# A change to a kernel

A Trainium2 kernel in Tile for eight cores. Each change is traced through the code before it is run; then its result is given, and at the end why.

## The inputs

From the reference program:

~~~python
kernel_name = 'mk_macaron_d2_jaxref_r4_cdb059'
~~~

The reference program's inputs, by name, type and shape, before any split over the cores:

~~~text
L0_attn_emb: bfloat16 [8, 512, 256]
L0_attn_W1: bfloat16 [256, 256]
L0_attn_W2: bfloat16 [256, 256]
L0_attn_W3: bfloat16 [256, 256]
L0_attn_Wo: bfloat16 [256, 256]
L0_ffn_gate_w: bfloat16 [2, 256]
L0_ffn_w1: bfloat16 [2, 256, 1024]
L0_ffn_b1: bfloat16 [2, 1024]
L0_ffn_w2: bfloat16 [2, 1024, 256]
L0_ffn_b2: bfloat16 [2, 256]
L0_ffn_sw1: bfloat16 [256, 1024]
L0_ffn_sb1: bfloat16 [1024]
L0_ffn_sw2: bfloat16 [1024, 256]
L0_ffn_sb2: bfloat16 [256]
L1_attn_Wq: bfloat16 [256, 1024]
L1_attn_Wk: bfloat16 [256, 256]
L1_attn_Wv: bfloat16 [256, 256]
L1_attn_Wo: bfloat16 [1024, 256]
L1_ffn_w_gate: bfloat16 [704, 256]
L1_ffn_w_up: bfloat16 [704, 256]
L1_ffn_w_down: bfloat16 [256, 704]
~~~

## The kernel

This version passes the check below.

~~~python
import math
import numpy as np
import ml_dtypes
import concourse.bass as bass
import concourse.tile as tile
from concourse import mybir
BF = mybir.dt.bfloat16
F32 = mybir.dt.float32
U16 = mybir.dt.uint16
U32 = mybir.dt.uint32
ALU = mybir.AluOpType
ACTF = mybir.ActivationFunctionType
AX = mybir.AxisListType
ALL = ("core_a", "core_b", "hbm")
def input_shard_spec():
    return {
        "L0_attn_emb": (ALL, None, None),
        "L1_ffn_w_down": (ALL, None),
    }
def _consts():
    ident = np.eye(128, dtype=np.float32)
    r0 = np.zeros((128, 128), np.float32)
    for i in range(0, 128, 2):
        r0[i + 1, i] = -1.0
        r0[i, i + 1] = 1.0
    r1 = np.zeros((128, 128), np.float32)
    for h in range(0, 128, 64):
        for i in range(32):
            r1[h + i + 32, h + i] = -1.0
            r1[h + i, h + i + 32] = 1.0
    mats = np.concatenate([ident, r0, r1], axis=1).astype(ml_dtypes.bfloat16)
    inv0 = (1.0 / 10000.0 ** (np.arange(0, 32, 2, dtype=np.float32) / np.float32(32))).astype(np.float32)
    t0 = (np.arange(64)[None, :] * 8 + np.arange(8)[:, None]).astype(np.float32)
    f0 = np.repeat(inv0, 2)[:, None, None] * t0[None]
    f0 = np.tile(f0.reshape(32, 512), (4, 1)).astype(np.float32)
    inv1 = (1.0 / 10000.0 ** (np.arange(0, 64, 2, dtype=np.float32) / np.float32(64))).astype(np.float32)
    f1 = np.concatenate([inv1, inv1])[:, None] * np.arange(512, dtype=np.float32)[None]
    f1 = np.tile(f1, (2, 1)).astype(np.float32)
    tabs = np.concatenate([np.cos(f0), np.sin(f0), np.cos(f1), np.sin(f1)], axis=1).astype(np.float32)
    return mats, tabs
class K:
    pass
def kernel(tc: tile.TileContext, ins: dict, outs: list) -> None:
    nc = tc.nc
    from contextlib import ExitStack
    with ExitStack() as ctx:
        _build(ctx, tc, nc, ins, outs)
def _build(ctx, tc, nc, ins, outs):
    P = 128
    out = outs[0]
    cst = ctx.enter_context(tc.tile_pool(name="cst", bufs=1))
    wk = ctx.enter_context(tc.tile_pool(name="wk", bufs=2))
    sm = ctx.enter_context(tc.tile_pool(name="sm", bufs=4))
    ps = ctx.enter_context(tc.psum_pool(name="ps", bufs=1))
    def big():
        return ps.tile([P, 2, 512], F32, name="big", tag="big", bufs=2)
    def acc():
        return ps.tile([P, 512], F32, name="acc", tag="acc", bufs=3)
    def trp(cols):
        return ps.tile([P, cols], BF, name="trp", tag="tr", bufs=1)
    mats_np, tabs_np = _consts()
    mats_d = nc.inline_tensor(mats_np, name="c_mats")
    tabs_d = nc.inline_tensor(tabs_np, name="c_tabs")
    pid = nc.sync.partition_id()
    xb16 = cst.tile([P, 4, 256], BF, name="xb16")
    nc.sync.dma_start(xb16[:], ins["L0_attn_emb"][0, :, :].rearrange("(t p) e -> p t e", p=P))
    mats = cst.tile([P, 384], BF, name="mats")
    nc.scalar.dma_start(mats[:], mats_d[:, :])
    ident = mats[:, 0:128]
    gw = cst.tile([P, 2, 256], BF, name="gw")
    nc.scalar.dma_start(gw[:], ins["L0_ffn_gate_w"][:, :].partition_broadcast(P))
    bias_r = cst.tile([24, 128], BF, name="bias_r")
    nc.sync.dma_start(bias_r[0:16, :], ins["L0_ffn_b1"][:, :].rearrange("e (j p) -> (e j) p", p=P))
    nc.sync.dma_start(bias_r[16:24, :], ins["L0_ffn_sb1"][:].rearrange("(j p) -> j p", p=P))
    w1 = []
    w2 = []
    for e in range(3):
        a = cst.tile([P, 2, 1024], BF, name=f"w1_{e}")
        b = cst.tile([P, 8, 256], BF, name=f"w2_{e}")
        src1 = ins["L0_ffn_sw1"][:, :] if e == 2 else ins["L0_ffn_w1"][e, :, :]
        src2 = ins["L0_ffn_sw2"][:, :] if e == 2 else ins["L0_ffn_w2"][e, :, :]
        w1.append((a, src1))
        w2.append((b, src2))
    for e in (2, 0, 1):
        nc.sync.dma_start(w1[e][0][:], w1[e][1].rearrange("(k p) n -> p k n", p=P))
        nc.sync.dma_start(w2[e][0][:], w2[e][1].rearrange("(j p) n -> p j n", p=P))
    w1 = [a for a, _ in w1]
    w2 = [a for a, _ in w2]
    b2b = cst.tile([P, 3, 256], BF, name="b2b")
    nc.scalar.dma_start(b2b[:, 0:2, :], ins["L0_ffn_b2"][:, :].partition_broadcast(P))
    nc.scalar.dma_start(b2b[:, 2, :], ins["L0_ffn_sb2"][:].partition_broadcast(P))
    gu_raw = cst.tile([88, 2, 256], BF, name="gu_raw")
    for i, nm in enumerate(("L1_ffn_w_gate", "L1_ffn_w_up")):
        v = ins[nm][:, :].rearrange("(b j) k -> j b k", j=16)
        for jj in range(2):
            nc.sync.dma_start(
                gu_raw[jj * 44 : (jj + 1) * 44, i, :], v[bass.ds(pid * 2 + jj, 1), :, :].rearrange("o b k -> (o b) k")
            )
    dn_raw = cst.tile([32, 704], BF, name="dn_raw")
    nc.sync.dma_start(dn_raw[:], ins["L1_ffn_w_down"][:, :])
    tabs = cst.tile([P, 4, 512], F32, name="tabs")
    nc.sync.dma_start(tabs[:], tabs_d[:, :].rearrange("p (a f) -> p a f", a=4))
    wa_raw = cst.tile([P, 4, 2, 256], BF, name="wa_raw")
    for i, nm in enumerate(("L0_attn_W1", "L0_attn_W2", "L0_attn_W3", "L0_attn_Wo")):
        nc.sync.dma_start(wa_raw[:, i, :, :], ins[nm][:, :].rearrange("(m p) e -> p m e", p=P))
    wq_raw = cst.tile([P, 2, 1024], BF, name="wq_raw")
    nc.sync.dma_start(wq_raw[:], ins["L1_attn_Wq"][:, :].rearrange("(k p) n -> p k n", p=P))
    wkv = cst.tile([P, 2, 2, 256], BF, name="wkv")
    nc.sync.dma_start(wkv[:, :, 0, :], ins["L1_attn_Wk"][:, :].rearrange("(k p) n -> p k n", p=P))
    nc.sync.dma_start(wkv[:, :, 1, :], ins["L1_attn_Wv"][:, :].rearrange("(k p) n -> p k n", p=P))
    wo1 = cst.tile([P, 8, 256], BF, name="wo1")
    nc.sync.dma_start(wo1[:], ins["L1_attn_Wo"][:, :].rearrange("(c p) n -> p c n", p=P))
    X = [cst.tile([P, 256], F32, name=f"X{t}") for t in range(4)]
    for t in range(4):
        nc.gpsimd.tensor_copy(X[t][:], xb16[:, t, :])
    mhalf = cst.tile([P, 2], F32, name="mhalf")
    nc.gpsimd.memset(mhalf[:], -0.5)
    gd = cst.tile([P, 256], F32, name="gd")
    nc.vector.tensor_sub(gd[:], gw[:, 1, :], gw[:, 0, :])
    bt = trp(32)
    nc.tensor.transpose(bt[:, 0:24], bias_r[:], ident[0:24, 0:24])
    bias = cst.tile([P, 24], F32, name="bias")
    nc.vector.tensor_copy(bias[:], bt[:, 0:24])
    wq = cst.tile([P, 2, 1024], BF, name="wq")
    wo_pm = cst.tile([P, 2, 256], BF, name="wo_pm")
    b2h = cst.tile([P, 256], F32, name="b2h")
    nc.gpsimd.tensor_add(b2h[:], b2b[:, 0, :], b2b[:, 1, :])
    nc.gpsimd.tensor_add(b2h[:], b2h[:], b2b[:, 2, :])
    nc.gpsimd.tensor_scalar(b2h[:], b2h[:], 0.5, None, ALU.mult)
    def ln_stats(t):
        st = sm.tile([P, 6], F32, name="st")
        nc.vector.bn_stats(st[:], X[t][:])
        mv = sm.tile([P, 2], F32, name="mv")
        nc.vector.bn_aggr(mv[:], st[:])
        ve = sm.tile([P, 1], F32, name="ve")
        nc.gpsimd.tensor_scalar(ve[:], mv[:, 1:2], 1e-5, None, ALU.add)
        rs = sm.tile([P, 1], F32, name="rs")
        nc.gpsimd.tensor_tensor(rs[:], ve[:], mhalf[:, 0:1], ALU.pow)
        return mv, rs
    def normed(t, dst, mv, rs):
        nc.vector.tensor_scalar(dst, X[t][:], mv[:, 0:1], rs[:], ALU.subtract, ALU.mult)
    flip = [0]
    def evac(dst, src):
        flip[0] ^= 1
        if flip[0]:
            nc.vector.tensor_copy(dst, src)
        else:
            nc.scalar.copy(dst, src)
    def ffn0(hf):
        xT = wk.tile([P, 3, 2, 256], BF, name="xT")
        xpre = []
        for q in range(2):
            t = 2 * hf + q
            mv, rs = ln_stats(t)
            xn = wk.tile([P, 3, 256], BF, name="xn3")
            normed(t, xn[:, 2, :], mv, rs)
            junk = wk.tile([P, 256], F32, name="junk")
            g = sm.tile([P, 1], F32, name="g")
            nc.vector.scalar_tensor_tensor(
                junk[:], X[t][:], mv[:, 0:1], gd[:], ALU.subtract, ALU.mult, accum_out=g[:]
            )
            m1 = sm.tile([P, 1], F32, name="m1")
            nc.vector.tensor_scalar(m1[:], g[:], 0.0, None, ALU.is_gt)
            nc.vector.tensor_scalar(xn[:, 1, :], xn[:, 2, :], m1[:], None, ALU.mult)
            nc.vector.tensor_sub(xn[:, 0, :], xn[:, 2, :], xn[:, 1, :])
            tp = trp(768)
            for e in (2, 0, 1):
                for k in range(2):
                    nc.tensor.transpose(
                        tp[:, (e * 2 + k) * 128 : (e * 2 + k + 1) * 128], xn[:, e, k * 128 : (k + 1) * 128], ident
                    )
            evac(xT[:, :, :, q * 128 : (q + 1) * 128], tp[:].rearrange("p (e k t) -> p e k t", e=3, k=2))
            xp = wk.tile([P, 256], F32, name="xp", bufs=4)
            nc.gpsimd.tensor_add(xp[:], X[t][:], b2h[:])
            xpre.append(xp)
        yield
        ac = [acc(), acc()]
        todo = []
        def second(item):
            n, e, j, hT = item
            for q in range(2):
                nc.tensor.matmul(
                    ac[q][:, 0:256],
                    lhsT=hT[:, q * 128 : (q + 1) * 128],
                    rhs=w2[e][:, j, :],
                    start=(n == 0),
                    stop=(n == 23),
                )
        n = 0
        for e in (2, 0, 1):
            for jp in range(4):
                hp = big()
                for ji in range(2):
                    j = jp * 2 + ji
                    for k in range(2):
                        nc.tensor.matmul(
                            hp[:, ji, 0:256],
                            lhsT=w1[e][:, k, j * 128 : (j + 1) * 128],
                            rhs=xT[:, e, k, :],
                            start=(k == 0),
                            stop=(k == 1),
                        )
                    hT = wk.tile([P, 256], BF, name="hT", bufs=8)
                    bc = bias[:, e * 8 + j : e * 8 + j + 1]
                    if ji == 0:
                        nc.scalar.activation(hT[:], hp[:, ji, 0:256], ACTF.Relu, bias=bc)
                    else:
                        nc.vector.tensor_scalar(hT[:], hp[:, ji, 0:256], bc, 0.0, ALU.add, ALU.max)
                    todo.append((n, e, j, hT))
                    n += 1
                    if len(todo) > 3:
                        second(todo.pop(0))
                    yield
        while todo:
            second(todo.pop(0))
        for q in range(2):
            t = 2 * hf + q
            nc.vector.scalar_tensor_tensor(X[t][:], ac[q][:, 0:256], 0.5, xpre[q][:], ALU.mult, ALU.add)
        yield
    waT = cst.tile([P, 3, 2, 256], BF, name="waT")
    woT = cst.tile([P, 2, 256], BF, name="woT")
    def attn0_weights():
        for m in range(2):
            nc.gpsimd.tensor_copy(
                wo_pm[:, m, :].rearrange("p (q s) -> p q s", q=8),
                wa_raw[:, 3, m, :].rearrange("p (s q) -> p q s", q=8),
            )
        for k in range(2):
            for cp in range(2):
                nc.gpsimd.tensor_copy(
                    wq[:, k, cp * 512 : (cp + 1) * 512].rearrange("p (g e d) -> p g e d", g=4, e=2),
                    wq_raw[:, k, cp * 512 : (cp + 1) * 512].rearrange("p (e g d) -> p g e d", e=2, g=4),
                )
        for i in range(3):
            tp = trp(512)
            for m in range(2):
                for k in range(2):
                    nc.tensor.transpose(
                        tp[:, k * 256 + m * 128 : k * 256 + (m + 1) * 128],
                        wa_raw[:, i, m, k * 128 : (k + 1) * 128],
                        ident,
                    )
            evac(waT[:, i, :, :], tp[:].rearrange("p (k n) -> p k n", k=2))
        tp = trp(512)
        for m in range(2):
            for kc in range(2):
                nc.tensor.transpose(
                    tp[:, kc * 256 + m * 128 : kc * 256 + (m + 1) * 128],
                    wo_pm[:, m, kc * 128 : (kc + 1) * 128],
                    ident,
                )
        evac(woT[:], tp[:].rearrange("p (k n) -> p k n", k=2))
    o0 = cst.tile([P, 2, 2, 256], BF, name="o0")
    def attn0(hh):
        xT = wk.tile([P, 2, 256], BF, name="xTa")
        for q in range(2):
            t = 2 * hh + q
            mv, rs = ln_stats(t)
            xn = wk.tile([P, 256], BF, name="xn1")
            normed(t, xn[:], mv, rs)
            tp = trp(256)
            for k in range(2):
                nc.tensor.transpose(tp[:, k * 128 : (k + 1) * 128], xn[:, k * 128 : (k + 1) * 128], ident)
            evac(xT[:, :, q * 128 : (q + 1) * 128], tp[:].rearrange("p (k t) -> p k t", k=2))
            yield
        qk = big()
        for w in range(2):
            for pb in range(8):
                for g in range(4):
                    for k in range(2):
                        nc.tensor.matmul(
                            qk[32 * g : 32 * g + 32, w, pb * 64 : (pb + 1) * 64],
                            lhsT=waT[:, w, k, pb * 32 : (pb + 1) * 32],
                            rhs=xT[:, k, g * 64 : (g + 1) * 64],
                            start=(k == 0),
                            stop=(k == 1),
                            tile_position=(0, 32 * g),
                        )
                yield
        A = wk.tile([P, 2, 512], BF, name="A0", tag="A")
        B = wk.tile([P, 2, 512], BF, name="B0", tag="B")
        for w in range(2):
            nc.vector.tensor_mul(A[:, w, :], qk[:, w, :], tabs[:, 0, :])
            nc.vector.tensor_mul(B[:, w, :], qk[:, w, :], tabs[:, 1, :])
        rp = big()
        for w in range(2):
            nc.tensor.matmul(rp[:, w, :], lhsT=ident, rhs=A[:, w, :], start=True, stop=False)
            nc.tensor.matmul(rp[:, w, :], lhsT=mats[:, 128:256], rhs=B[:, w, :], start=False, stop=True)
        qkT = wk.tile([P, 2, 512], BF, name="qkT0")
        nc.scalar.copy(
            qkT[:, 0, :].rearrange("p (u b s) -> p b u s", u=2, b=8), rp[:, 0, :].rearrange("p (b u s) -> p b u s", b=8, u=2)
        )
        nc.vector.tensor_copy(qkT[:, 1, :], rp[:, 1, :])
        yield
        vp = acc()
        for g in range(4):
            for o in range(2):
                for k in range(2):
                    nc.tensor.matmul(
                        vp[64 * o : 64 * o + 64, g * 128 : (g + 1) * 128],
                        lhsT=xT[:, k, g * 64 : (g + 1) * 64],
                        rhs=waT[:, 2, k, :].rearrange("p (kt o d) -> p o kt d", o=2, d=32)[:, o, :, :],
                        start=(k == 0),
                        stop=(k == 1),
                    )
        v0 = wk.tile([P, 4, 4, 33], BF, name="v0")
        nc.gpsimd.memset(v0[:], 1.0)
        nc.vector.tensor_copy(v0[:, :, :, 0:32], vp[:].rearrange("p (g kt d) -> p g kt d", g=4, kt=4))
        yield
        ac = [acc(), acc()]
        for pr in range(2):
            ex = wk.tile([P, 4, 2, 512], BF, name="ex", tag="ex")
            for kt in range(4):
                sp = big()
                for gi in range(2):
                    g = 2 * pr + gi
                    nc.tensor.matmul(
                        sp[:, gi, :],
                        lhsT=qkT[32 * g : 32 * g + 32, 1, kt * 128 : (kt + 1) * 128],
                        rhs=qkT[32 * g : 32 * g + 32, 0, :],
                        start=True,
                        stop=True,
                    )
                nc.scalar.activation(ex[:, kt, :, :], sp[:], ACTF.Exp, scale=1.0 / math.sqrt(8.0))
                yield
            for gi in range(2):
                g = 2 * pr + gi
                for u in range(2):
                    for kc in range(2):
                        for kt in range(4):
                            nc.tensor.matmul(
                                ac[u][:, (kc * 4 + g) * 33 : (kc * 4 + g + 1) * 33],
                                lhsT=ex[:, kt, gi, (u * 2 + kc) * 128 : (u * 2 + kc + 1) * 128],
                                rhs=v0[:, g, kt, :],
                                start=(kt == 0),
                                stop=(kt == 3),
                            )
                yield
        for u in range(2):
            av = ac[u][:, 0:264].rearrange("p (kc g d) -> p kc g d", kc=2, g=4)
            rd = sm.tile([P, 2, 4, 1], F32, name="rd0")
            nc.vector.reciprocal(rd[:], av[:, :, :, 32:33])
            nc.vector.tensor_mul(
                o0[:, u, :, hh * 128 : (hh + 1) * 128].rearrange("p kc (g d) -> p kc g d", g=4),
                av[:, :, :, 0:32],
                rd[:].to_broadcast([P, 2, 4, 32]),
            )
        yield
    def attn0_out():
        for u in range(2):
            for st in range(2):
                t = u * 2 + st
                f = acc()
                for kc in range(2):
                    nc.tensor.matmul(
                        f[:, 0:256],
                        lhsT=woT[:, kc, st * 128 : (st + 1) * 128],
                        rhs=o0[:, u, kc, :],
                        start=(kc == 0),
                        stop=(kc == 1),
                    )
                nc.vector.tensor_add(X[t][:], X[t][:], f[:, 0:256])
    def quant_w(dst, src, rows, nb):
        n = nb * 16
        am = sm.tile([P, 44], F32, name="am_w", bufs=2)
        nc.vector.tensor_reduce(am[0:rows, 0:nb], src, axis=AX.X, op=ALU.max, apply_absolute_value=True)
        sc = sm.tile([P, 44], F32, name="sc_w", bufs=2)
        nc.vector.tensor_scalar(sc[0:rows, 0:nb], am[0:rows, 0:nb], 1.0 / 6.0, 1e-12, ALU.mult, ALU.max)
        iv = sm.tile([P, 44], F32, name="iv_w", bufs=2)
        nc.vector.reciprocal(iv[0:rows, 0:nb], sc[0:rows, 0:nb])
        nc.vector.tensor_scalar(iv[0:rows, 0:nb], iv[0:rows, 0:nb], 1.0 - 2.0**-22, None, ALU.mult)
        v = wk.tile([P, 704], F32, name="v_w", bufs=1)
        C = wk.tile([P, 704], F32, name="C_w", bufs=1)
        vv = v[0:rows, 0:n].rearrange("p (b j) -> p b j", j=16)
        cv = C[0:rows, 0:n].rearrange("p (b j) -> p b j", j=16)
        nc.vector.tensor_mul(vv, src, iv[0:rows, 0:nb].unsqueeze(2).to_broadcast([rows, nb, 16]))
        nc.vector.tensor_scalar(
            C[0:rows, 0:n].bitcast(U32), v[0:rows, 0:n].bitcast(U32), 0x7F800000, 0x00400000, ALU.bitwise_and, ALU.bitwise_or
        )
        nc.vector.tensor_scalar(C[0:rows, 0:n], C[0:rows, 0:n], 2.0**22, 1.5 * 2.0**22, ALU.mult, ALU.max)
        nc.vector.tensor_add(v[0:rows, 0:n], v[0:rows, 0:n], C[0:rows, 0:n])
        nc.vector.tensor_sub(v[0:rows, 0:n], v[0:rows, 0:n], C[0:rows, 0:n])
        nc.vector.tensor_mul(dst, vv, sc[0:rows, 0:nb].unsqueeze(2).to_broadcast([rows, nb, 16]))
    def quant_a(dst, src, nb):
        n = nb * 16
        am = sm.tile([P, 44], F32, name="am")
        nc.vector.tensor_reduce(
            am[:, 0:nb], src.rearrange("p j b -> p b j"), axis=AX.X, op=ALU.max, apply_absolute_value=True
        )
        sc = sm.tile([P, 44], F32, name="sc")
        nc.vector.tensor_scalar(sc[:, 0:nb], am[:, 0:nb], 1.0 / 6.0, 1e-12, ALU.mult, ALU.max)
        s16 = sm.tile([P, 44], BF, name="s16")
        nc.vector.tensor_copy(s16[:, 0:nb], sc[:, 0:nb])
        i16 = sm.tile([P, 44], BF, name="i16")
        with nc.allow_low_precision("bf16 reciprocal of the block scale"):
            nc.vector.reciprocal(i16[:, 0:nb], sc[:, 0:nb])
        v = wk.tile([P, 704], BF, name="v_a")
        C = wk.tile([P, 704], BF, name="C_a")
        r = wk.tile([P, 704], BF, name="r_a")
        def jb(x):
            return x[:, 0:n].rearrange("p (j b) -> p j b", j=16)
        def bc(x):
            return x[:, 0:nb].unsqueeze(1).to_broadcast([P, 16, nb])
        nc.vector.tensor_mul(jb(v), src, bc(i16))
        nc.vector.tensor_scalar(C[:, 0:n].bitcast(U16), v[:, 0:n].bitcast(U16), 0x7F80, 0x0040, ALU.bitwise_and, ALU.bitwise_or)
        nc.vector.tensor_scalar(C[:, 0:n], C[:, 0:n], 64.0, 96.0, ALU.mult, ALU.max)
        nc.vector.tensor_add(r[:, 0:n], v[:, 0:n], C[:, 0:n])
        nc.vector.tensor_sub(r[:, 0:n], r[:, 0:n], C[:, 0:n])
        nc.vector.tensor_mul(dst, jb(r), bc(s16))
    NG = 544
    mine = cst.tile([P, NG], BF, name="mine")
    G = cst.tile([P, 8, NG], BF, name="G")
    def fp4_weights():
        nc.gpsimd.memset(mine[:], 0.0)
        guq = cst.tile([88, 2, 256], BF, name="guq")
        for i in range(2):
            quant_w(
                guq[:, i, :].rearrange("p (j b) -> p b j", j=16),
                gu_raw[:, i, :].rearrange("p (b j) -> p b j", j=16),
                88,
                16,
            )
        dnq = cst.tile([32, 704], BF, name="dnq")
        quant_w(
            dnq[:, :].rearrange("p (j b) -> p b j", j=16),
            dn_raw[:, :].rearrange("p (b j) -> p b j", j=16),
            32,
            44,
        )
        tp = trp(544)
        for i in range(2):
            for k in range(2):
                o = i * 176 + k * 88
                nc.tensor.transpose(tp[:, o : o + 88], guq[:, i, k * 128 : (k + 1) * 128], ident[0:88, 0:88])
        for c in range(6):
            w = 128 if c < 5 else 64
            o = 352 + c * 32
            nc.tensor.transpose(tp[0:w, o : o + 32], dnq[:, c * 128 : c * 128 + w], ident[0:32, 0:32])
        nc.vector.tensor_copy(mine[:, 0:512], tp[:, 0:512])
        nc.vector.tensor_copy(mine[0:64, 512:544], tp[0:64, 512:544])
        with tc.collective(replica_groups=[list(range(8))], shared_outs=[G[:]], sems=1) as cc:
            (recv,) = cc.sems
            inc = cc.remote_dma_broadcast_einops(G[:], mine[:], remote_sem=recv, repeat="R p f -> S p R f")
            cc.wait_inc(recv, inc, acquire=[G[:]])
    def ffn1(t, dst):
        mv, rs = ln_stats(t)
        xn = wk.tile([P, 256], BF, name="xn4", tag="xn1")
        nc.vector.tensor_scalar(
            xn[:].rearrange("p (j b) -> p b j", j=16),
            X[t][:].rearrange("p (b j) -> p b j", j=16),
            mv[:, 0:1],
            rs[:],
            ALU.subtract,
            ALU.mult,
        )
        xq = wk.tile([P, 256], BF, name="xq")
        quant_a(xq[:].rearrange("p (j b) -> p j b", j=16), xn[:].rearrange("p (j b) -> p j b", j=16), 16)
        tp = trp(256)
        for k in range(2):
            nc.tensor.transpose(tp[:, k * 128 : (k + 1) * 128], xq[:, k * 128 : (k + 1) * 128], ident)
        yield
        xqT = wk.tile([P, 2, 128], BF, name="xqT")
        nc.scalar.copy(xqT[:], tp[:].rearrange("p (k t) -> p k t", k=2))
        yield
        h = wk.tile([P, 2, 352], BF, name="h1")
        for hv in range(2):
            gu = big()
            for i in range(2):
                for k in range(2):
                    nc.tensor.matmul(
                        gu[:, i, 0:352],
                        lhsT=xqT[:, k, :],
                        rhs=G[:, hv * 4 : hv * 4 + 4, i * 176 + k * 88 : i * 176 + (k + 1) * 88],
                        start=(k == 0),
                        stop=(k == 1),
                    )
            th = wk.tile([P, 352], BF, name="th")
            nc.scalar.activation(th[:], gu[:, 0, 0:352], ACTF.Tanh, scale=0.5)
            s = wk.tile([P, 352], BF, name="sg")
            nc.vector.scalar_tensor_tensor(s[:], th[:], 1.0, gu[:, 0, 0:352], ALU.add, ALU.mult)
            nc.vector.tensor_mul(h[:, hv, :], s[:], gu[:, 1, 0:352])
            yield
        hq = wk.tile([P, 704], BF, name="hq")
        quant_a(hq[:].rearrange("p (j b) -> p j b", j=16), h[:].rearrange("p a (j b) -> p (a j) b", j=8), 44)
        yield
        tp = trp(768)
        for c in range(6):
            w = 128 if c < 5 else 64
            nc.tensor.transpose(tp[0:w, c * 128 : (c + 1) * 128], hq[:, c * 128 : c * 128 + w], ident)
        hT = wk.tile([P, 6, 128], BF, name="hqT")
        nc.scalar.copy(hT[:, 0:5, :], tp[:, 0:640].rearrange("p (c t) -> p c t", c=5))
        nc.scalar.copy(hT[0:64, 5, :], tp[0:64, 640:768])
        a = acc()
        for c in range(6):
            w = 128 if c < 5 else 64
            nc.tensor.matmul(
                a[:, 0:256],
                lhsT=hT[0:w, c, :],
                rhs=G[0:w, :, 352 + c * 32 : 352 + (c + 1) * 32],
                start=(c == 0),
                stop=(c == 5),
            )
        nc.vector.scalar_tensor_tensor(dst, a[:, 0:256], 0.25, X[t][:], ALU.mult, ALU.add)
        yield
    xT1 = cst.tile([P, 2, 512], BF, name="xT1")
    qT = cst.tile([P, 8, 512], BF, name="qT")
    kT = cst.tile([P, 2, 512], BF, name="kT")
    v1 = cst.tile([P, 4, 4, 65], BF, name="v1")
    def attn1_pre(hf):
        if hf == 0:
            nc.gpsimd.memset(v1[:], 1.0)
        ts = slice(hf * 256, hf * 256 + 256)
        for q in range(2):
            t = 2 * hf + q
            mv, rs = ln_stats(t)
            xn = wk.tile([P, 256], BF, name="xn1")
            normed(t, xn[:], mv, rs)
            tp = trp(256)
            for k in range(2):
                nc.tensor.transpose(tp[:, k * 128 : (k + 1) * 128], xn[:, k * 128 : (k + 1) * 128], ident)
            evac(xT1[:, :, t * 128 : (t + 1) * 128], tp[:].rearrange("p (k t) -> p k t", k=2))
            yield
        todo = []
        def second(item):
            i, A, B = item
            rp = acc()
            nc.tensor.matmul(rp[:], lhsT=ident, rhs=A[:], start=True, stop=False)
            nc.tensor.matmul(rp[:], lhsT=mats[:, 256:384], rhs=B[:], start=False, stop=True)
            dst = kT[:, :, ts] if i == 0 else qT[:, 2 * (i - 1) : 2 * i, ts]
            nc.scalar.copy(dst, rp[:].rearrange("p (m t) -> p m t", m=2))
        for i in range(5):
            qp = acc()
            for m in range(2):
                for k in range(2):
                    if i == 0:
                        lt = wkv[:, k, 0, m * 128 : (m + 1) * 128]
                    else:
                        mm = (i - 1) * 2 + m
                        lt = wq[:, k, mm * 128 : (mm + 1) * 128]
                    nc.tensor.matmul(
                        qp[:, m * 256 : (m + 1) * 256], lhsT=lt, rhs=xT1[:, k, ts], start=(k == 0), stop=(k == 1)
                    )
            A = wk.tile([P, 2, 256], BF, name="A1", tag="A")
            B = wk.tile([P, 2, 256], BF, name="B1", tag="B")
            qv = qp[:].rearrange("p (m t) -> p m t", m=2)
            nc.vector.tensor_mul(A[:], qv, tabs[:, 2, ts].unsqueeze(1).to_broadcast([P, 2, 256]))
            nc.vector.tensor_mul(B[:], qv, tabs[:, 3, ts].unsqueeze(1).to_broadcast([P, 2, 256]))
            todo.append((i, A, B))
            if len(todo) > 1:
                second(todo.pop(0))
            yield
        while todo:
            second(todo.pop(0))
        for q in range(2):
            t = 2 * hf + q
            vp = acc()
            for k in range(2):
                nc.tensor.matmul(
                    vp[:, 0:256],
                    lhsT=xT1[:, k, t * 128 : (t + 1) * 128],
                    rhs=wkv[:, k, 1, :],
                    start=(k == 0),
                    stop=(k == 1),
                )
            nc.vector.tensor_copy(v1[:, t, :, 0:64], vp[:, 0:256].rearrange("p (c d) -> p c d", c=4))
            yield
    def attn1(qt):
        o = wk.tile([P, 1024], BF, name="o1")
        todo = []
        def av(item):
            cp, ex = item
            for e in range(2):
                c = 2 * cp + e
                ac = acc()
                for g in range(4):
                    for kt in range(4):
                        nc.tensor.matmul(
                            ac[:, g * 65 : (g + 1) * 65],
                            lhsT=ex[:, kt, e, g * 128 : (g + 1) * 128],
                            rhs=v1[:, kt, c, :],
                            start=(kt == 0),
                            stop=(kt == 3),
                        )
                a = ac[:, 0:260].rearrange("p (g d) -> p g d", g=4)
                rd = sm.tile([P, 4, 1], F32, name="rd1")
                nc.vector.reciprocal(rd[:], a[:, :, 64:65])
                nc.vector.tensor_mul(
                    o[:, c * 256 : (c + 1) * 256].rearrange("p (g d) -> p g d", g=4),
                    a[:, :, 0:64],
                    rd[:].to_broadcast([P, 4, 64]),
                )
        for cp in range(2):
            ex = wk.tile([P, 4, 2, 512], BF, name="ex1", tag="ex")
            for kt in range(4):
                sp = big()
                for e in range(2):
                    nc.tensor.matmul(
                        sp[:, e, :],
                        lhsT=kT[64 * e : 64 * e + 64, cp, kt * 128 : (kt + 1) * 128],
                        rhs=qT[64 * e : 64 * e + 64, cp * 4 : cp * 4 + 4, qt * 128 : (qt + 1) * 128],
                        start=True,
                        stop=True,
                    )
                nc.scalar.activation(ex[:, kt, :, :], sp[:], ACTF.Exp, scale=0.125)
                yield
            todo.append((cp, ex))
            if len(todo) > 1:
                av(todo.pop(0))
                yield
        av(todo.pop(0))
        yield
        tp = trp(1024)
        for c in range(8):
            nc.tensor.transpose(tp[:, c * 128 : (c + 1) * 128], o[:, c * 128 : (c + 1) * 128], ident)
        oT = wk.tile([P, 8, 128], BF, name="oT")
        nc.vector.tensor_copy(oT[:], tp[:].rearrange("p (c t) -> p c t", c=8))
        f = acc()
        for c in range(8):
            nc.tensor.matmul(f[:, 0:256], lhsT=oT[:, c, :], rhs=wo1[:, c, :], start=(c == 0), stop=(c == 7))
        nc.vector.tensor_add(X[qt][:], X[qt][:], f[:, 0:256])
        yield
    def run(*gens):
        gens = [iter(g) for g in gens]
        while gens:
            for g in list(gens):
                try:
                    next(g)
                except StopIteration:
                    gens.remove(g)
    def chain(*gens):
        for g in gens:
            yield from g
    def send(t):
        with tc.collective(replica_groups=[list(range(8))], shared_outs=[every[t][:]], sems=1) as cc:
            (recv,) = cc.sems
            inc = cc.remote_dma_broadcast_einops(every[t][:], Y[t][:], remote_sem=recv, repeat="R p f -> S p R f")
            cc.wait_inc(recv, inc, acquire=[every[t][:]])
        nc.sync.dma_start(out[:, t * 128 : (t + 1) * 128, :].rearrange("r p f -> p r f"), every[t][:])
        yield
    every = [cst.tile([P, 8, 256], BF, name=f"every{t}", tag=f"every{t % 2}") for t in range(4)]
    Y = [cst.tile([P, 256], BF, name=f"Y{t}") for t in range(4)]
    run(ffn0(0))
    attn0_weights()
    run(attn0(0), ffn0(1))
    fp4_weights()
    run(attn0(1))
    attn0_out()
    run(ffn0(0))
    run(chain(ffn1(0, X[0][:]), ffn1(1, X[1][:])), ffn0(1))
    run(chain(ffn1(2, X[2][:]), ffn1(3, X[3][:])), attn1_pre(0))
    run(attn1_pre(1))
    run(attn1(0))
    for t in range(1, 4):
        run(chain(ffn1(t - 1, Y[t - 1][:]), send(t - 1)), attn1(t))
    run(chain(ffn1(3, Y[3][:]), send(3)))
~~~

## The check

Each version is built for the chip and then run in the instruction-level simulator with its race detector on. The run must end, and the outputs must be finite and agree with the reference within bounds. A version can fail by a data race, a semaphore race, a deadlock, NaN or inf, wrong values, a read of memory that it has not written, or a refusal by the build. The simulator fills memory that was never written with NaN and refuses most reads of bytes that still belong to an earlier tile. Tile gives a tile its slot at its first write; tiles of one tag take their slots in the order in which the code first writes them, while other ready work may be reordered; a deadlock over slots is found when the kernel is built. The race detector takes semaphore waits and drains, with what follows from them, as order. Queue order serves between TensorE's matmuls and transposes, except in the row-tile case below; on another engine it does not order a compute instruction's write after an earlier compute instruction's read, whatever the distance. It also counts as data races, when nothing orders them, two engines on one PSUM bank and 32-partition quadrant, reads included; two matmuls from different row tiles of one tiling mode into one bank and quadrant; and two Pool instructions in which different Q7 cores both read or both write the same 16 partitions, the cores being counted from each operand's start partition. A wait on an engine's compute instruction covers its earlier compute instructions. Most reads of SBUF or PSUM bytes last written under another tensor's name are refused, padding included.

## Change 1, to the kernel above

~~~diff
--- before.py
+++ after.py
@@ -8,6 +8,7 @@
 F32 = mybir.dt.float32
 U16 = mybir.dt.uint16
 U32 = mybir.dt.uint32
+I32 = mybir.dt.int32
 ALU = mybir.AluOpType
 ACTF = mybir.ActivationFunctionType
 AX = mybir.AxisListType
@@ -146,6 +147,44 @@
             nc.vector.tensor_copy(dst, src)
         else:
             nc.scalar.copy(dst, src)
+    den = cst.tile([P, 96], F32, name="den")
+    flags = cst.tile([P, 8, 2], BF, name="flags")
+    ones = cst.tile([P, 128], BF, name="ones")
+    nc.gpsimd.memset(ones[:], 1.0)
+    def guard_send():
+        lo = sm.tile([P, 96], F32, name="lo", bufs=1)
+        nc.vector.tensor_scalar(lo[:], den[:], 1e-30, None, ALU.is_gt)
+        ok = sm.tile([P, 96], BF, name="okb", bufs=1)
+        nc.vector.scalar_tensor_tensor(ok[:], den[:], 1e30, lo[:], ALU.is_lt, ALU.mult)
+        okm = sm.tile([P, 1], F32, name="okm", bufs=1)
+        nc.vector.tensor_reduce(okm[:], ok[:], axis=AX.X, op=ALU.min)
+        bad = sm.tile([P, 2], BF, name="bad", bufs=1)
+        nc.vector.tensor_scalar(bad[:], okm[:].to_broadcast([P, 2]), -1.0, 1.0, ALU.mult, ALU.add)
+        a = acc()
+        nc.tensor.matmul(a[:, 0:2], lhsT=ones[:], rhs=bad[:], start=True, stop=True)
+        fl = sm.tile([P, 2], BF, name="fl", bufs=1)
+        nc.vector.tensor_copy(fl[:], a[:, 0:2])
+        with tc.collective(replica_groups=[list(range(8))], shared_outs=[flags[:]], sems=1) as cc:
+            (recv,) = cc.sems
+            inc = cc.remote_dma_broadcast_einops(flags[:], fl[:], remote_sem=recv, repeat="R p f -> S p R f")
+            cc.wait_inc(recv, inc, acquire=[flags[:]])
+    def guard_value():
+        m = sm.tile([1, 1], I32, name="anybad", bufs=1)
+        nc.vector.tensor_reduce(m[:], flags[0:1, :, :], axis=AX.XY, op=ALU.max)
+        return nc.values_load(m[0:1, 0:1], min_val=0, max_val=128)
+    def true_max_exp(dst, lhsT, rhs, scale):
+        sp = big()
+        nc.tensor.matmul(sp[:, 0, :], lhsT=lhsT, rhs=rhs, start=True, stop=True)
+        mx = sm.tile([P, 1], F32, name="mx")
+        nc.vector.tensor_reduce(mx[:], sp[:, 0, :], axis=AX.X, op=ALU.max)
+        nm = sm.tile([P, 1], F32, name="nm")
+        nc.vector.tensor_scalar(nm[:], mx[:], -scale, None, ALU.mult)
+        e = wk.tile([P, 512], BF, name="esafe", tag="A")
+        nc.scalar.activation(e[:], sp[:, 0, :], ACTF.Exp, bias=nm[:], scale=scale)
+        tp = trp(512)
+        for kt in range(4):
+            nc.tensor.transpose(tp[:, kt * 128 : (kt + 1) * 128], e[:, kt * 128 : (kt + 1) * 128], ident)
+        nc.scalar.copy(dst, tp[:].rearrange("p (k q) -> p k q", k=4))
     def ffn0(hf):
         xT = wk.tile([P, 3, 2, 256], BF, name="xT")
         xpre = []
@@ -251,7 +290,7 @@
                 )
         evac(woT[:], tp[:].rearrange("p (k n) -> p k n", k=2))
     o0 = cst.tile([P, 2, 2, 256], BF, name="o0")
-    def attn0(hh):
+    def attn0(hh, safe=False):
         xT = wk.tile([P, 2, 256], BF, name="xTa")
         for q in range(2):
             t = 2 * hh + q
@@ -310,7 +349,17 @@
         ac = [acc(), acc()]
         for pr in range(2):
             ex = wk.tile([P, 4, 2, 512], BF, name="ex", tag="ex")
-            for kt in range(4):
+            if safe:
+                for gi in range(2):
+                    g = 2 * pr + gi
+                    for c in range(4):
+                        true_max_exp(
+                            ex[:, :, gi, c * 128 : (c + 1) * 128],
+                            qkT[32 * g : 32 * g + 32, 0, c * 128 : (c + 1) * 128],
+                            qkT[32 * g : 32 * g + 32, 1, :],
+                            1.0 / math.sqrt(8.0),
+                        )
+            for kt in range(0 if safe else 4):
                 sp = big()
                 for gi in range(2):
                     g = 2 * pr + gi
@@ -338,12 +387,13 @@
                 yield
         for u in range(2):
             av = ac[u][:, 0:264].rearrange("p (kc g d) -> p kc g d", kc=2, g=4)
-            rd = sm.tile([P, 2, 4, 1], F32, name="rd0")
-            nc.vector.reciprocal(rd[:], av[:, :, :, 32:33])
+            o = (hh * 2 + u) * 8
+            rd = den[:, o : o + 8].rearrange("p (kc g d) -> p kc g d", kc=2, d=1)
+            nc.vector.reciprocal(rd, av[:, :, :, 32:33])
             nc.vector.tensor_mul(
                 o0[:, u, :, hh * 128 : (hh + 1) * 128].rearrange("p kc (g d) -> p kc g d", g=4),
                 av[:, :, :, 0:32],
-                rd[:].to_broadcast([P, 2, 4, 32]),
+                rd.to_broadcast([P, 2, 4, 32]),
             )
         yield
     def attn0_out():
@@ -564,7 +614,7 @@
                 )
             nc.vector.tensor_copy(v1[:, t, :, 0:64], vp[:, 0:256].rearrange("p (c d) -> p c d", c=4))
             yield
-    def attn1(qt):
+    def attn1(qt, safe=False):
         o = wk.tile([P, 1024], BF, name="o1")
         todo = []
         def av(item):
@@ -582,16 +632,26 @@
                             stop=(kt == 3),
                         )
                 a = ac[:, 0:260].rearrange("p (g d) -> p g d", g=4)
-                rd = sm.tile([P, 4, 1], F32, name="rd1")
-                nc.vector.reciprocal(rd[:], a[:, :, 64:65])
+                s0 = 32 + qt * 16 + c * 4
+                rd = den[:, s0 : s0 + 4].unsqueeze(2)
+                nc.vector.reciprocal(rd, a[:, :, 64:65])
                 nc.vector.tensor_mul(
                     o[:, c * 256 : (c + 1) * 256].rearrange("p (g d) -> p g d", g=4),
                     a[:, :, 0:64],
-                    rd[:].to_broadcast([P, 4, 64]),
+                    rd.to_broadcast([P, 4, 64]),
                 )
         for cp in range(2):
             ex = wk.tile([P, 4, 2, 512], BF, name="ex1", tag="ex")
-            for kt in range(4):
+            if safe:
+                for e in range(2):
+                    for g in range(4):
+                        true_max_exp(
+                            ex[:, :, e, g * 128 : (g + 1) * 128],
+                            qT[64 * e : 64 * e + 64, cp * 4 + g, qt * 128 : (qt + 1) * 128],
+                            kT[64 * e : 64 * e + 64, cp, :],
+                            0.125,
+                        )
+            for kt in range(0 if safe else 4):
                 sp = big()
                 for e in range(2):
                     nc.tensor.matmul(
@@ -652,4 +712,15 @@
     run(attn1(0))
     for t in range(1, 4):
         run(chain(ffn1(t - 1, Y[t - 1][:]), send(t - 1)), attn1(t))
+    guard_send()
     run(chain(ffn1(3, Y[3][:]), send(3)))
+    anybad = guard_value()
+    with tc.If(anybad != 0):
+        for t in range(4):
+            nc.gpsimd.tensor_copy(X[t][:], xb16[:, t, :])
+        run(chain(ffn0(0), ffn0(1), attn0(0, True), attn0(1, True)))
+        attn0_out()
+        run(chain(ffn0(0), ffn0(1)))
+        run(chain(*[ffn1(t, X[t][:]) for t in range(4)], attn1_pre(0), attn1_pre(1)))
+        for t in range(4):
+            run(chain(attn1(t, True), ffn1(t, Y[t][:]), send(t)))
~~~

### Trace

1. The diff, hunk by hunk.
- Hunk 1 adds `I32`.
- Hunk 2 adds the cst tiles `den` (384 B), `flags` (32 B) and `ones` (256 B), plus `guard_send`, `guard_value` and `true_max_exp`. These touch new `sm` tags, one `acc` slot, `big`, `tr` and wk tag "A".
- Hunk 3 gives `attn0` a `safe` argument.
- Hunk 4 adds the safe path filling `ex`.
- Hunk 5 replaces `rd0` by `den[:, o : o + 8]`.
- Hunks 6 and 7 do the same for `attn1`, with `den[:, s0 : s0 + 4]` and a safe path.
- Hunk 8 calls `guard_send()` before the last send, loads `anybad`, and adds a `tc.If` that recomputes everything and calls `send(t)` for t = 0..3 again.

2. Space. Growth is 672 B in cst and about 1 KiB in `sm`, while `rd0` and `rd1` leave. The large entries are cst near 109.5 kB and wk near 89.2 kB. With `sm` the total is near 205 kB against about 208 KiB, a margin of about 8 kB. `esafe` is 1024 B in tag "A", whose slots are already 2048 B, so it adds nothing. PSUM stays at 4 + 3 + 1 = 8 banks. Space closes.

3. Is every column of `den` written before `lo` reads it?
- `attn0`: `o = (hh * 2 + u) * 8` gives 0, 8, 16, 24, each 8 wide, covering 0..31.
- `attn1`: `s0 = 32 + qt * 16 + c * 4`. First is qt 0, c 0 at 32; a middle one is qt 1, c 2 at 56; last is qt 3, c 3 at 92..95.

All 96 columns are written under the name `den`, and `guard_send()` stands after `attn1(3)`. Nothing unwritten is read.

4. The views. `den[:, o:o+8]` rearranged with kc=2, d=1 gives [P,2,4,1], matching `av[:, :, :, 32:33]`. `unsqueeze(2)` gives [P,4,1], matching `a[:, :, 64:65]`. Both are fp32 SBUF outputs with one PSUM input on VectorE, which is legal.

5. Guard arithmetic. `lo` is 1 where the reciprocal exceeds 1e-30, `ok` also asks for less than 1e30, and `okm` is the row minimum. `bad = 1 - okm` is 0 for ordinary data. The matmul with `ones` (lhsT 128×128, rhs [128,2]) puts the count of bad rows on every partition. That value is at most 128, exact in bf16. `flags[0:1, :, :]` then reduces to an int32 in 0..128. The minima and maxima accumulate nothing in low precision. All cores get the same flags, so they would branch alike.

6. `true_max_exp`. Does the orientation fit `ex`? With lhsT = 128 queries and rhs = 512 keys, `sp[:, 0, :]` is [query, key], and the row maximum is per query. Four transposes give [key, query] per kt, copied to `ex[:, :, gi, c*128:...]`, which is the layout the second matmul uses. VectorE reads `sp` first, and ScalarE needs `nm`, which follows from that read, so the two reads of the bank are ordered. The bias `nm[:]` is a [P,1] fp32 pointer, which ACTIVATE takes. Row tiles with different `g` write fresh `big` slots, each reused only after ScalarE has read it. This place closes.

7. Does the conditional body reuse rotating tiles safely? Helpers such as `ffn0`, `attn0`, `ffn1` and `attn1` call `wk.tile`, `big()` and `acc()` anew on each call, so each call has its own tiles with its own last access. Tiles made once, outside any function, that the conditional body writes again need a separate look: `X`, `Y`, `o0`, `den`, `qT`, `kT`, `v1`, `xT1` and `every`. All but `every` have a tag of their own in a bufs=1 pool, so returning to them costs only ordinary waits.

8. `every` is different. The line is `every = [cst.tile([P, 8, 256], BF, name=f"every{t}", tag=f"every{t % 2}") for t in range(4)]`, with cst at bufs=1. There are therefore two slots: tag every0 for `every[0]` and `every[2]`, and tag every1 for `every[1]` and `every[3]`. The four tile objects are made once.

Before the change the accesses by t were:
- `send(0)`: the broadcast writes `every[0]` and the output DMA reads it, its last access.
- `send(2)`: first write of `every[2]`, waiting for the release of `every[0]`, which depended only on accesses in `send(0)`.

Tags every1 behaved the same with `send(1)` and `send(3)`. No cycle existed there.

9. After the change the loop `for t in range(4): run(chain(attn1(t, True), ffn1(t, Y[t][:]), send(t)))` stands inside `tc.If`. For t = 0 it writes and reads the same object `every[0]` once more. A tile's release depends on all of its accessors, and the conditional accesses count. So the release of `every[0]` now follows the `send(0)` inside the If.

Walking the slot: `send(0)` gives `every[0]` the single every0 slot. `send(2)` in the main loop (t = 3 of `range(1, 4)`) first writes `every[2]` and needs that slot, so it needs the If finished.

10. Could the If be taken ahead of `send(2)` to break the wait? Its contents are one discrete unit for scheduling.
- The unit itself contains `send(2)` again, an access of `every[2]` that must follow the main `send(2)` write.
- It also contains `ffn1(2, Y[2][:])`, which overwrites `Y[2]` after the main `send(2)` has read it.
- The condition needs `flags`, which needs `den` from `attn1(3)`, and the body rewrites `X[2]` and `den`, ordered after their main readers.

So the If waits for the main `send(2)`, the main `send(2)` waits for the slot of `every[0]`, and that slot waits for the If. The cycle does not depend on the value of `anybad`, because it lies in the schedule. `every[1]` and `every[3]` form the same cycle through `send(1)` and `send(3)`.

11. Remaining places. `guard_send` uses its own `flags` tile and its own collective, and here its `recv` semaphore is separate. Its `acc()` slot is read by one VectorE copy and freed. Whether the builder accepts a collective inside an If is not shown by the printed lines, and the Trainium skill does not say.

12. Weighing. Arithmetic, shapes, operands and written columns all hold. The one certain fault is the slot cycle on tags every0 and every1, met by the scheduler at build on every order. The lesser possibility is an earlier builder refusal of something in the conditional body. The forecast is a deadlock over the slot of `every[0]`, found while the kernel is built.

Verdict before the run: it deadlocks (chance of passing: 5 in 100).

### Result

The version deadlocked.

~~~text
concourse.bass_interp.DeadlockException: Deadlock detected!
Tile every2_190 (needed by I-3026, InstRemoteDMABroadcastHostgenTriggerAnt from kernel.py::694) is waiting for a slot of tag 'every0' of pool 'cst' (bufs=1); all of that tag's slots are held by every0_188.
If the tiles on a line above must be live at the same time, raise bufs= for their tag or give some of them another tag.
Core 0, ins I-3028, InstRemoteDMABroadcastHostgenTriggerAnt from kernel.py::696 deadlocked waiting for instruction I-3026, InstRemoteDMABroadcastHostgenTriggerAnt from kernel.py::694 to complete in instruction I-3028
Core 0, ins I-3029, InstRemoteWaitInc from kernel.py::697 deadlocked waiting for instruction I-3028, InstRemoteDMABroadcastHostgenTriggerAnt from kernel.py::696 to complete in instruction I-3029
Core 0, ins I-3029, InstRemoteWaitInc from kernel.py::697 deadlocked waiting for instruction I-3026, InstRemoteDMABroadcastHostgenTriggerAnt from kernel.py::694 to start in instruction I-3029
Core 0, ins I-3030, InstDMACopy from kernel.py::698 deadlocked waiting for instruction I-3029, InstRemoteWaitInc from kernel.py::697 to complete in instruction I-3030
Core 0, ins I-3148, InstRemoteDMABroadcastHostgenTriggerAnt from kernel.py::167 deadlocked waiting for instruction I-3029, InstRemoteWaitInc from kernel.py::697 to start in instruction I-3148
Core 0, ins I-3149, InstRegisterAlu from kernel.py::167 deadlocked waiting for instruction I-3028, InstRemoteDMABroadcastHostgenTriggerAnt from kernel.py::696 to start in instruction I-3149
Core 0, ins I-3150, InstRemoteDMABroadcastHostgenTriggerAnt from kernel.py::169 deadlocked waiting for instruction I-3148, InstRemoteDMABroadcastHostgenTriggerAnt from kernel.py::167 to complete in instruction I-3150
Core 0, ins I-3150, InstRemoteDMABroadcastHostgenTriggerAnt from kernel.py::169 deadlocked waiting for instruction I-3149, InstRegisterAlu from kernel.py::167 to start in instruction I-3150
[cut]
~~~

## Trying a fix

Steps 8 to 10 of the trace found this fault: every2_190 is the main send(2) tile needed by I-3026, and every0_188 holds the single slot of tag 'every0' through the conditional send(0). A repair is a new tile object for each call of send.

~~~diff
--- before.py
+++ after.py
@@ -692,11 +692,11 @@
             yield from g
     def send(t):
-        with tc.collective(replica_groups=[list(range(8))], shared_outs=[every[t][:]], sems=1) as cc:
+        ev = cst.tile([P, 8, 256], BF, name=f"every{t}", tag=f"every{t % 2}")
+        with tc.collective(replica_groups=[list(range(8))], shared_outs=[ev[:]], sems=1) as cc:
             (recv,) = cc.sems
-            inc = cc.remote_dma_broadcast_einops(every[t][:], Y[t][:], remote_sem=recv, repeat="R p f -> S p R f")
-            cc.wait_inc(recv, inc, acquire=[every[t][:]])
-        nc.sync.dma_start(out[:, t * 128 : (t + 1) * 128, :].rearrange("r p f -> p r f"), every[t][:])
-        yield
-    every = [cst.tile([P, 8, 256], BF, name=f"every{t}", tag=f"every{t % 2}") for t in range(4)]
+            inc = cc.remote_dma_broadcast_einops(ev[:], Y[t][:], remote_sem=recv, repeat="R p f -> S p R f")
+            cc.wait_inc(recv, inc, acquire=[ev[:]])
+        nc.sync.dma_start(out[:, t * 128 : (t + 1) * 128, :].rearrange("r p f -> p r f"), ev[:])
+        yield
     Y = [cst.tile([P, 256], BF, name=f"Y{t}") for t in range(4)]
     run(ffn0(0))
~~~

Each tile now has its last access in its own send, so the slot of every0 passes from main send(0) to main send(2), then to the conditional send(0) and send(2); every1 likewise. Two slots remain, so space is unchanged. The risk is a second fault hidden so far: the register load, a collective inside the conditional arm, or a race at the added flag exchange. Ordinary data leaves the arm untaken, which favours passing. Chance of passing: 72 in 100.

The patched version passed the check.

The run confirms that the build finds an order with a collective inside the arm, and that the outputs pass; the patched version was not run on a chip. The patch cures the fault and gives up nothing: `tc.If`, all its sends and both 4096-byte slots stay, and no order is added that the slots did not already need. The arm's values are not proven, since the trace's step 5 gives `bad` as 0 for ordinary data, which leaves the arm untaken.

## Why change 1 failed

What decides the case is the language's release rule: a tile gives up its slot only after all of its accessors, and an access inside a conditional counts as much as one outside. The run bears it out. The passing kernel has the same list `every` and the same shared tags, but it calls `send(t)` once for each t. Every access to one object therefore lay in one call, and the release waited for nothing later than that call's output DMA.

On a chip. The build stops while the instructions are being ordered, so no program exists and nothing reaches a chip.

The trace in hindsight. Steps 8 to 10 decided it, and they hold: they put `every[0]` and `every[2]` in one slot, moved the release of `every[0]` behind the conditional, and showed that the conditional cannot precede the main `send(2)`. Step 10 also gives tag `every1` the same cycle; the printed part of the message does not show it, and the code supports it.

Step 11 left open whether a collective is accepted inside an If. The patched version still calls `send` there, so the build accepts it. Step 11 calls the semaphore of `guard_send` separate, but did not mention that `guard_send` is itself queued behind the stuck send, as I-3148 shows. The space and PSUM totals of step 2 stand; its 109.5 kB for cst is the figure without the 672 added bytes, and with them cst is about 110.2 kB.

To carry over. When a change calls a helper a second time, check whether it uses tile objects created once outside it that share a tag with fewer slots than tiles. A later access to the first tile postpones its release. Where that access must itself follow the first write of the tile that needs the slot, the two wait on each other.
